# A change to a kernel

A Trainium2 kernel in raw Bass. Each change is traced through the code before it is run; then its result is given, and at the end why.

## The inputs

From the reference program:

~~~python
kernel_name = 'mk_conv_preact_d1_conv_nchw128_225164'
_drawn_inputs = setup_inputs
def setup_inputs(seed: int = 0):
    np.random.seed(seed)
    _w = jnp.asarray
    def _rec_inputs():
        import jax
        import jax.numpy as jnp
        _gk = jax.random.key(seed)
        x = -0.0002091 + 1 * jax.random.normal(jax.random.fold_in(_gk, 1), (64, 128, 56, 56), jnp.float32)
        return x
    x = _rec_inputs()
    def _L0_conv_setup():
        import jax, jax.numpy as jnp
        import numpy as np
        BN_EPS = 1e-05
        def binary_activation(x):
            out_fwd = jnp.sign(x)
            m1 = (x < -1.0).astype(x.dtype)
            m2 = (x < 0.0).astype(x.dtype)
            m3 = (x < 1.0).astype(x.dtype)
            out1 = -1.0 * m1 + (x * x + 2.0 * x) * (1.0 - m1)
            out2 = out1 * m2 + (-x * x + 2.0 * x) * (1.0 - m2)
            out3 = out2 * m3 + 1.0 * (1.0 - m3)
            return jax.lax.stop_gradient(out_fwd - out3) + out3
        def binary_conv3x3(x, w, stride=1):
            scale = jax.lax.stop_gradient(jnp.mean(jnp.abs(w), axis=(1, 2, 3), keepdims=True))
            bw_no_grad = jax.lax.stop_gradient(scale * jnp.sign(w))
            cw = jnp.clip(w, -1.0, 1.0)
            bw = bw_no_grad - jax.lax.stop_gradient(cw) + cw
            return jax.lax.conv_general_dilated(x, bw, window_strides=(stride, stride), padding=[(1, 1), (1, 1)], dimension_numbers=('NCHW', 'OIHW', 'NCHW'))
        def batchnorm_inference(y, gamma, beta, mean, var):
            inv = gamma * jax.lax.rsqrt(var + BN_EPS)
            return y * inv[None, :, None, None] + (beta - mean * inv)[None, :, None, None]
        key = jax.random.key(seed)
        k1, k2, k3 = jax.random.split(key, 3)
        N, Cin, Cout, H, W = (64, 128, 128, 56, 56)
        x = jax.random.normal(k1, (N, Cin, H, W), dtype=jnp.float32)
        weight = jax.random.normal(k2, (Cout, Cin, 3, 3), dtype=jnp.float32) * 0.1
        gamma = jnp.ones((Cout,), dtype=jnp.float32)
        beta = jnp.zeros((Cout,), dtype=jnp.float32)
        bn_mean = jnp.zeros((Cout,), dtype=jnp.float32)
        bn_var = jax.random.uniform(k3, (Cout,), dtype=jnp.float32)
        return {'x': x, 'weight': weight, 'gamma': gamma, 'beta': beta, 'bn_mean': bn_mean, 'bn_var': bn_var}
    _L0_conv_all = _L0_conv_setup()
    _L0_conv_in = {k: v for k, v in _L0_conv_all.items() if k in ('weight', 'gamma', 'beta', 'bn_mean', 'bn_var', )}
    del _L0_conv_all
    return {
        "x": x,
        "L0_conv_weight": _L0_conv_in["weight"],
        "L0_conv_gamma": _L0_conv_in["gamma"],
        "L0_conv_beta": _L0_conv_in["beta"],
        "L0_conv_bn_mean": _L0_conv_in["bn_mean"],
        "L0_conv_bn_var": _L0_conv_in["bn_var"],
    }
def setup_inputs(seed=0):
    import zlib
    import numpy as np
    out = dict(_drawn_inputs(seed))
    spreads = {'L0_conv_gamma': (1.0, 0.2), 'L0_conv_beta': (0.0, 0.513), 'L0_conv_bn_mean': (0.0, 0.328)}
    factors = {}
    for name, (base, spread) in spreads.items():
        noise = np.random.default_rng([zlib.crc32(name.encode()), seed]).standard_normal(out[name].shape)
        drawn = base * np.exp(spread * noise) if base else spread * noise
        out[name] = jnp.asarray(drawn.astype(out[name].dtype))
    for name, factor in factors.items():
        out[name] = (out[name] * factor).astype(out[name].dtype)
    return out
~~~

## The kernel

This version passes the check below.

~~~python
from contextlib import ExitStack
import concourse.bass as bass
from concourse import mybir
F32 = mybir.dt.float32
F32R = mybir.dt.float32r
BF16 = mybir.dt.bfloat16
FP16 = mybir.dt.float16
FP8 = mybir.dt.float8e4
ALU = mybir.AluOpType
ACT = mybir.ActivationFunctionType
AX_X = mybir.AxisListType.X
GN_EPS = 1e-5
BN_EPS = 1e-5
GROUPS = 32
B = 3072.0
def gn_binary_conv_kernel(nc: bass.Bass, x: bass.AP, weight: bass.AP, gamma: bass.AP, beta: bass.AP,
                          bn_mean: bass.AP, bn_var: bass.AP, out: bass.AP):
    N, C, H, W = x.shape
    O, _, KH, KW = weight.shape
    assert C == 128 and O == 128 and KH == 3 and KW == 3 and H % 8 == 0 and N % 2 == 0
    CG = C // GROUPS
    HW = H * W
    TAPS = KH * KW
    TERMS = C * TAPS
    assert 2 * TERMS < B and TERMS * (B + 1) < 2 ** 24
    UNIT = 2.0 ** -20
    TICK = 2.0 ** -24
    assert TERMS < 2048 and B * UNIT / TICK < 65504
    P = N // 2
    NB = 6
    ROWS = 8
    CHUNK = ROWS * W
    CHUNKS = H // ROWS
    GR = [(0, 4), (4, 7)]
    G = len(GR)
    GRL = [(0, 2), (2, 4), (4, 6), (6, 7)]
    PKR = [(0, 28), (28, 56)]
    PKN = len(PKR)
    PKR0 = [(0, 9), (9, 25), (25, 56)]
    HALF = HW // 2
    PIECE0 = 392
    PIECE = 448
    DPIECES = HW // PIECE
    TUP = 2 * DPIECES
    TUP0 = 2 * (HW // PIECE0)
    JP = 2
    JN = HW // JP
    WP = W + 2
    TURNS = 4
    assert CHUNKS == 7 and CHUNK <= 512 and DPIECES * PIECE == HW and JP * JN == HW
    x_v = x.rearrange("n c h w -> n c (h w)")
    out_v = out.rearrange("n c h w -> n c (h w)")
    w_v = weight.rearrange("o c kh kw -> o (c kh kw)")
    taps = [(ky, kx) for ky in range(KH) for kx in range(KW)]
    def there(n):
        return 0 <= n < P
    def rows(n):
        return PKR0 if n == 0 else PKR
    def packs(n, p):
        return p + 1 if n == 0 else len(PKR0) + PKN * (n - 1) + p + 1
    def signs(n, h, p):
        first = 1 if h == 0 else len(PKR0)
        return min(p + 1, first) if n == 0 else first + PKN * (n - 1) + p + 1
    def landed(n):
        return 16 * (n // NB if n % NB == 0 else n // NB + 1)
    def groups(n):
        return GRL if n == P - 1 else GR
    def group_of(n, c):
        return [lo <= c < hi for lo, hi in groups(n)].index(True)
    with ExitStack() as ctx:
        def sb(name, shape, dt=F32):
            return ctx.enter_context(nc.sbuf_tensor(name, shape, dt))
        def psum(name, shape, dt=F32):
            return ctx.enter_context(nc.psum_tensor(name, shape, dt))
        def sem(name):
            return ctx.enter_context(nc.semaphore(name))
        xt = [sb(f"xt{i}", [C, 2, HW]) for i in range(NB)]
        s = sb("s", [C, 2, H, W], FP8)
        pk = [sb(f"pk{i}", [C, H + 2, WP], F32R) for i in range(2)]
        bot = sb("bot", [O, HW], FP16)
        junk = sb("junk", [C, HW], FP8)
        tuples = [sb(f"tuples{i}", [C, TUP, 3]) for i in range(2)]
        tuples_first = [sb(f"tuples_first{h}", [C, TUP0, 3]) for h in range(2)]
        chan_first = sb("chan_first", [C, 2, 3])
        chan = [sb(f"chan{i}", [C, 2, 3]) for i in range(2)]
        spread = sb("spread", [C, 2, CG, 3])
        group = [sb(f"group{i}", [C, 2, 2]) for i in range(2)]
        vare = sb("vare", [C, 2])
        rstd = sb("rstd", [C, 2])
        xscale = [sb(f"xscale{i}", [C, 2]) for i in range(2)]
        mr = sb("mr", [C, 2])
        xbias = [sb(f"xbias{i}", [C, 2]) for i in range(2)]
        ident = sb("ident", [C, C], BF16)
        negb = sb("negb", [C, C], FP16)
        same = sb("same", [C, GROUPS, CG])
        place = sb("place", [C, CG])
        halfneg = sb("halfneg", [C, 2])
        gneps = sb("gneps", [C, 2])
        one = sb("one", [C, 2])
        wraw = xt[NB - 1][:, 1, 0:C * TAPS]
        wsign = xt[NB - 1][:, 1, C * TAPS:C * TAPS * 3 // 2].bitcast(BF16).rearrange("o (c t) -> o c t", t=TAPS)
        wT = sb("wT", [C, TAPS, O], F32R)
        wsum = sb("wsum", [O, 1])
        bn = sb("bn", [O, 4])
        bnvare = sb("bnvare", [O, 1])
        bnr = sb("bnr", [O, 1])
        inv = sb("inv", [O, 1])
        minv = sb("minv", [O, 1])
        obias = sb("obias", [O, 2])
        wmean = sb("wmean", [O, 2])
        oscale = [sb(f"oscale{i}", [O, 1]) for i in range(2)]
        conv = psum("conv", [O, CHUNKS, 512])
        small = psum("small", [C, 512])
        x_loaded = [[sem(f"x_loaded{i}_{h}") for h in range(2)] for i in range(NB)]
        half_loaded = [[sem(f"half_loaded{h}_{i}") for i in range(2)] for h in range(2)]
        stored = [[sem(f"stored{i}_{h}") for h in range(2)] for i in range(NB)]
        w_loaded = sem("w_loaded")
        bn_loaded = sem("bn_loaded")
        pool_step = sem("pool_step")
        ident_ready = sem("ident_ready")
        same_ready = sem("same_ready")
        bn_ready = sem("bn_ready")
        w_signed = sem("w_signed")
        w_turned = sem("w_turned")
        w_ready = sem("w_ready")
        const_ready = sem("const_ready")
        place_ready = sem("place_ready")
        wmean_ready = sem("wmean_ready")
        oscale_ready = sem("oscale_ready")
        act_mean = sem("act_mean")
        act_square = sem("act_square")
        pieces_done = sem("pieces_done")
        first_pieces = sem("first_pieces")
        first_chan = sem("first_chan")
        first_spread = sem("first_spread")
        first_summed = sem("first_summed")
        chan_ready = sem("chan_ready")
        spread_ready = sem("spread_ready")
        summed = sem("summed")
        group_ready = sem("group_ready")
        vare_ready = sem("vare_ready")
        rstd_ready = sem("rstd_ready")
        mr_ready = sem("mr_ready")
        affine_ready = sem("affine_ready")
        signed = [sem(f"signed{h}") for h in range(2)]
        scaled = [sem(f"scaled{h}") for h in range(2)]
        packed = sem("packed")
        sums_done = sem("sums_done")
        bot_ready = sem("bot_ready")
        top_ready = sem("top_ready")
        top_done = sem("top_done")
        bot_done = sem("bot_done")
        block = ctx.enter_context(nc.Block())
        @block.sync
        def _(sp):
            def weights():
                sp.dma_start(wraw, w_v).then_inc(w_loaded, 16)
            def load(n, h):
                b = n % NB
                if n >= NB:
                    sp.wait_ge(stored[b][h], 16 * (n // NB))
                elif n == NB - 1 and h == 1:
                    sp.wait_ge(w_signed, 2)
                    sp.wait_ge(w_turned, 1)
                if n == 0:
                    for i in range(2):
                        sp.dma_start(xt[0][:, h, i * HALF:(i + 1) * HALF], x_v[h, :, i * HALF:(i + 1) * HALF])\
                            .then_inc(half_loaded[h][i], 16)
                else:
                    sp.dma_start(xt[b][:, h, :], x_v[2 * n + h]).then_inc(x_loaded[b][h], 16)
            def store_first(n):
                sp.wait_ge(top_done, G * (n + 1))
                sp.dma_start(out_v[2 * n], xt[n % NB][:, 0, :]).then_inc(stored[n % NB][0], 16)
            def store_second(n):
                sp.wait_ge(bot_done, G * (n + 1))
                sp.dma_start(out_v[2 * n + 1], xt[n % NB][:, 1, :]).then_inc(stored[n % NB][1], 16)
            def store_first_group(n, g):
                lo, hi = groups(n)[g][0] * CHUNK, groups(n)[g][1] * CHUNK
                sp.wait_ge(top_done, G * n + g + 1)
                sp.dma_start(out_v[2 * n, :, lo:hi], xt[n % NB][:, 0, lo:hi]).then_inc(stored[n % NB][0], 16)
            def store_second_group(n, g):
                lo, hi = groups(n)[g][0] * CHUNK, groups(n)[g][1] * CHUNK
                sp.wait_ge(bot_done, G * n + g + 1)
                sp.dma_start(out_v[2 * n + 1, :, lo:hi], xt[n % NB][:, 1, lo:hi]).then_inc(stored[n % NB][1], 16)
            weights()
            for n in range(NB):
                load(n, 0)
                load(n, 1)
            for n in range(-1, P - 1, 2):
                for m in (n, n + 1):
                    if 0 <= m < P - 2:
                        store_first(m)
                        store_second(m)
                for m in (n + NB, n + NB + 1):
                    if NB <= m < P:
                        load(m, 0)
                        load(m, 1)
            for g in range(G):
                store_first_group(P - 2, g)
                store_second_group(P - 2, g)
            for g in range(2):
                store_first_group(P - 1, g)
                store_second_group(P - 1, g)
            for g in range(2, len(GRL)):
                store_second_group(P - 1, g)
                store_first_group(P - 1, g)
            for b in range(NB):
                for h in range(2):
                    last = (P - 1 - b) // NB * NB + b
                    sp.wait_ge(stored[b][h], 16 * (last // NB + (len(groups(last)) if last >= P - 2 else 1)))
        @block.gpsimd
        def _(pool):
            count = [0]
            def chain(ins):
                count[0] += 1
                ins.then_inc(pool_step, 1)
                pool.wait_ge(pool_step, count[0])
            chain(pool.memset(ident[:, :], 0.0))
            pool.affine_select(out=ident[:, :], in_=ident[:, :], compare_op=ALU.not_equal, fill=1.0, base=0,
                               pattern=[[-1, C]], channel_multiplier=1).then_inc(ident_ready, 1)
            chain(pool.memset(same[:, :, :], 1.0))
            chain(pool.affine_select(out=same[:, :, :], in_=same[:, :, :], compare_op=ALU.is_ge, fill=0.0, base=0,
                                     pattern=[[-CG, GROUPS], [0, CG]], channel_multiplier=1))
            pool.affine_select(out=same[:, :, :], in_=same[:, :, :], compare_op=ALU.is_ge, fill=0.0, base=CG - 1,
                               pattern=[[CG, GROUPS], [0, CG]], channel_multiplier=-1).then_inc(same_ready, 1)
            chain(pool.memset(halfneg[:, :], -0.5))
            chain(pool.memset(gneps[:, :], GN_EPS))
            chain(pool.memset(one[:, :], 1.0))
            def normalization():
                pool.wait_ge(bn_loaded, 64)
                chain(pool.tensor_scalar(bnvare[:, :], bn[:, 3:4], BN_EPS, None, ALU.add))
                chain(pool.tensor_tensor(bnr[:, :], bnvare[:, :], halfneg[:, 0:1], ALU.pow))
                chain(pool.tensor_tensor(inv[:, :], bnr[:, :], bn[:, 0:1], ALU.mult))
                chain(pool.tensor_tensor(minv[:, :], inv[:, :], bn[:, 2:3], ALU.mult))
                chain(pool.tensor_tensor(obias[:, 0:1], bn[:, 1:2], minv[:, :], ALU.subtract))
                pool.tensor_tensor(obias[:, 1:2], bn[:, 1:2], minv[:, :], ALU.subtract).then_inc(bn_ready, 1)
                pool.wait_ge(bn_ready, 1)
            def parameters(n):
                pool.wait_ge(group_ready, 2 * (n + 1))
                pool.tensor_tensor(vare[:, :], group[n % 2][:, :, 1], gneps[:, :], ALU.add).then_inc(vare_ready, 1)
                pool.wait_ge(vare_ready, n + 1)
                pool.tensor_tensor(rstd[:, :], vare[:, :], halfneg[:, :], ALU.pow).then_inc(rstd_ready, 1)
                pool.wait_ge(rstd_ready, n + 1)
                pool.tensor_tensor(mr[:, :], group[n % 2][:, :, 0], rstd[:, :], ALU.mult).then_inc(mr_ready, 1)
                pool.tensor_tensor(xscale[n % 2][:, :], rstd[:, :], one[:, :], ALU.add).then_inc(affine_ready, 1)
                pool.wait_ge(mr_ready, n + 1)
                pool.tensor_tensor(xbias[n % 2][:, :], obias[:, :], mr[:, :], ALU.subtract).then_inc(affine_ready, 1)
                pool.wait_ge(affine_ready, 2 * (n + 1))
            def scale(n, h, q):
                pool.wait_ge(signed[h], signs(n, h, len(rows(n)) - 1))
                if h == 1 and q == JP - 1 and there(n + 1):
                    pool.wait_ge(packed, packs(n + 1, 0))
                part = xt[n % NB][:, h, q * JN:(q + 1) * JN]
                pool.tensor_scalar(part, part, xscale[n % 2][:, h:h + 1], xbias[n % 2][:, h:h + 1], ALU.mult, ALU.add)\
                    .then_inc(scaled[h], 1)
            def spread_first(h):
                pool.wait_ge(first_chan, h + 1)
                pool.tensor_tensor(spread[:, h, :, :], chan_first[:, h, :].unsqueeze(1).to_broadcast([C, CG, 3]),
                                   place[:, :].unsqueeze(2).to_broadcast([C, CG, 3]), ALU.mult)\
                    .then_inc(first_spread, 1)
            def spread_out(n):
                if n == 1:
                    pool.wait_ge(first_summed, 2)
                else:
                    pool.wait_ge(summed, n - 1)
                pool.wait_ge(act_square, n)
                pool.wait_ge(chan_ready, n)
                pool.tensor_tensor(spread[:, :, :, :], chan[n % 2][:, :, :].unsqueeze(2).to_broadcast([C, 2, CG, 3]),
                                   place[:, :].unsqueeze(1).unsqueeze(3).to_broadcast([C, 2, CG, 3]), ALU.mult)\
                    .then_inc(spread_ready, 1)
            pool.wait_ge(place_ready, 1)
            spread_first(0)
            spread_first(1)
            normalization()
            parameters(0)
            spread_out(1)
            scale(0, 1, 0)
            scale(0, 0, 0)
            scale(0, 0, 1)
            spread_out(2)
            scale(0, 1, 1)
            parameters(1)
            scale(1, 0, 0)
            scale(1, 0, 1)
            scale(1, 1, 0)
            spread_out(3)
            scale(1, 1, 1)
            parameters(2)
            for n in range(2, P):
                if n == P - 2:
                    parameters(n + 1)
                scale(n, 0, 0)
                scale(n, 0, 1)
                scale(n, 1, 0)
                scale(n, 1, 1)
                if there(n + 2):
                    spread_out(n + 2)
                if n < P - 2:
                    parameters(n + 1)
        @block.scalar
        def _(act):
            for i, vec in enumerate((gamma, beta, bn_mean, bn_var)):
                act.dma_start(bn[:, i:i + 1], vec.rearrange("(c a) -> c a", a=1)).then_inc(bn_loaded, 16)
            def weights():
                act.wait_ge(w_loaded, 16)
                act.activation(wsign.rearrange("o c t -> o (c t)"), wraw, ACT.Sign).then_inc(w_signed, 1)
                act.activation(wraw, wraw, ACT.Abs, accum_out=wsum[:, :]).then_inc(w_signed, 1)
                act.wait_ge(w_turned, 1)
                for t in range(0, TAPS, TURNS):
                    m = min(TURNS, TAPS - t)
                    act.activation(wT[:, t:t + m, :].rearrange("c t o -> c (t o)"),
                                   conv[:, t // TURNS, :].bitcast(BF16)[:, 0:m * O], ACT.Copy, scale=UNIT)\
                        .then_inc(w_ready, 1)
            def mean(n):
                b = n % NB
                if n >= 3:
                    act.wait_ge(spread_ready, n - 2)
                if n >= 2:
                    act.wait_ge(act_square, n - 1)
                act.wait_ge(x_loaded[b][0], landed(n))
                act.activation(junk[:, :], xt[b][:, 0, :], ACT.Copy, saturate=False, scale=1.0 / HW,
                               accum_out=chan[n % 2][:, 0, 1:2]).then_inc(act_mean, 1)
            def squares(n):
                act.wait_ge(act_mean, n)
                act.activation(junk[:, :], xt[n % NB][:, 0, :], ACT.Square, saturate=False, scale=-1.0,
                               bias=chan[n % 2][:, 0, 1:2], accum_out=chan[n % 2][:, 0, 2:3]).then_inc(act_square, 1)
            def sign(n, h, p):
                act.wait_ge(group_ready, 2 * n + h + 1)
                if n >= 1:
                    act.wait_ge(packed, packs(n - 1, len(rows(n - 1)) - 1))
                lo, hi = (0, H) if n == 0 and h == 0 else rows(n)[p]
                act.activation(s[:, h, lo:hi, :].rearrange("c h w -> c (h w)"), xt[n % NB][:, h, lo * W:hi * W], ACT.Sign,
                               saturate=False, scale=-1.0, bias=group[n % 2][:, h, 0:1]).then_inc(signed[h], 1)
            def signs_of(n, p):
                sign(n, 0, p)
                sign(n, 1, p)
            def second(n, g):
                lo, hi = groups(n)[g]
                act.wait_ge(sums_done, G * n + g + 1)
                if n >= 1:
                    before = G * (n - 1) + group_of(n - 1, lo) + 1
                    act.wait_ge(bot_done, before)
                    act.wait_ge(top_ready, before)
                act.activation(bot[:, lo * CHUNK:hi * CHUNK].rearrange("o (q m) -> o q m", q=hi - lo),
                               conv[:, lo:hi, 0:CHUNK], ACT.Copy, scale=TICK / (B * UNIT)).then_inc(bot_ready, 1)
            act.wait_ge(const_ready, 1)
            weights()
            sign(0, 0, 0)
            mean(1)
            sign(0, 1, 0)
            sign(0, 1, 1)
            squares(1)
            sign(0, 1, 2)
            mean(2)
            squares(2)
            signs_of(1, 0)
            second(0, 0)
            second(0, 1)
            sign(1, 0, 1)
            mean(3)
            sign(1, 1, 1)
            squares(3)
            signs_of(2, 0)
            second(1, 0)
            signs_of(2, 1)
            second(1, 1)
            mean(4)
            signs_of(3, 0)
            second(2, 0)
            squares(4)
            signs_of(3, 1)
            second(2, 1)
            mean(5)
            signs_of(4, 0)
            for n in range(3, P):
                second(n, 0)
                if there(n + 2):
                    squares(n + 2)
                if there(n + 1):
                    signs_of(n + 1, 1)
                for g in range(1, len(groups(n))):
                    second(n, g)
                if there(n + 3):
                    mean(n + 3)
                if there(n + 2):
                    signs_of(n + 2, 0)
        @block.tensor
        def _(pe):
            pe.wait_ge(ident_ready, 1)
            pe.wait_ge(w_signed, 1)
            for t in range(TAPS):
                turned = conv[:, t // TURNS, :].bitcast(BF16)[:, (t % TURNS) * O:(t % TURNS + 1) * O]
                last = pe.transpose(turned, wsign[:, :, t], ident[:, :])
            last.then_inc(w_turned, 1)
            pe.wait_ge(same_ready, 1)
            pe.wait_ge(const_ready, 2)
            def sum_first(h):
                pe.wait_ge(first_spread, h + 1)
                if h == 1:
                    pe.wait_ge(group_ready, 1)
                pe.matmul(small[:, h * CG * 3:(h + 1) * CG * 3], same[:, :, :].rearrange("c g k -> c (g k)"),
                          spread[:, h, :, :].rearrange("c k j -> c (k j)"), start=True, stop=True)\
                    .then_inc(first_summed, 1)
            def sum_group(n):
                pe.wait_ge(spread_ready, n)
                pe.wait_ge(group_ready, 2 * n)
                pe.matmul(small[:, 0:2 * CG * 3], same[:, :, :].rearrange("c g k -> c (g k)"),
                          spread[:, :, :, :].rearrange("c i k j -> c (i k j)"), start=True, stop=True)\
                    .then_inc(summed, 1)
            def sums(n, c):
                g = group_of(n, c)
                need = [hi >= min(H, ROWS * (c + 1) + 1) for lo, hi in rows(n)].index(True)
                pe.wait_ge(packed, packs(n, need))
                if n >= 1:
                    pe.wait_ge(top_done, G * (n - 1) + group_of(n - 1, c) + 1)
                for t in range(TAPS):
                    ky, kx = taps[t]
                    last = pe.matmul(conv[:, c, 0:CHUNK], wT[:, t, :],
                                     pk[n % 2][:, c * ROWS + ky:(c + 1) * ROWS + ky, kx:kx + W],
                                     start=(t == 0), stop=(t == TAPS - 1))
                if c + 1 == groups(n)[g][1]:
                    last.then_inc(sums_done, 1)
            def take_out(n, g):
                pe.wait_ge(bot_ready, G * n + g + 1)
                for c in range(*groups(n)[g]):
                    last = pe.matmul(conv[:, c, 0:CHUNK], negb[:, :], bot[:, c * CHUNK:(c + 1) * CHUNK],
                                     start=False, stop=True, skip_group_check=True)
                last.then_inc(top_ready, 1)
            sum_first(0)
            sum_first(1)
            pe.wait_ge(w_ready, (TAPS + TURNS - 1) // TURNS)
            for n in range(P + 1):
                if there(n):
                    sums(n, 0)
                    if n != 2:
                        sums(n, 1)
                if n == P:
                    for g in range(2, len(GRL)):
                        take_out(n - 1, g)
                elif n >= 2:
                    take_out(n - 1, 1)
                if there(n):
                    if n == 2:
                        sums(n, 1)
                    sums(n, 2)
                    if n == P - 1:
                        take_out(n, 0)
                    sums(n, 3)
                    if n == 0:
                        sum_group(1)
                    sums(n, 4)
                    if n >= 2:
                        take_out(n, 1 if n == P - 1 else 0)
                    sums(n, 5)
                    if n == 1:
                        take_out(n, 0)
                        sum_group(3)
                    sums(n, 6)
                    if n == 0:
                        take_out(0, 0)
                        take_out(0, 1)
                        sum_group(2)
                if n >= 2 and there(n + 2):
                    sum_group(n + 2)
        @block.vector
        def _(dve):
            for b in range(2):
                dve.memset(pk[b][:, 0:1, :].bitcast(F32), 0.0)
                dve.memset(pk[b][:, H + 1:H + 2, :].bitcast(F32), 0.0)
                dve.memset(pk[b][:, 1:H + 1, 0:1].bitcast(F32), 0.0)
                dve.memset(pk[b][:, 1:H + 1, WP - 1:WP].bitcast(F32), 0.0)
                dve.memset(chan[b][:, 0, 0:1], float(HW))
                dve.memset(chan[b][:, 1, 0:1], 1.0)
                last = dve.memset(chan_first[:, b, 0:1], 1.0)
            last.then_inc(const_ready, 1)
            dve.wait_ge(ident_ready, 1)
            dve.tensor_scalar(negb[:, :], ident[:, :], -B * UNIT / TICK, None, ALU.mult).then_inc(const_ready, 1)
            dve.tensor_reduce(place[:, :], ident[:, :].rearrange("c (g k) -> c k g", k=CG), AX_X, ALU.add)\
                .then_inc(place_ready, 1)
            dve.wait_ge(place_ready, 1)
            def normalization():
                dve.wait_ge(w_signed, 2)
                for i, step in enumerate((UNIT, TICK)):
                    last = dve.tensor_scalar(wmean[:, i:i + 1], wsum[:, :], -1.0 / (TERMS * step), None, ALU.mult)
                last.then_inc(wmean_ready, 1)
                dve.wait_ge(wmean_ready, 1)
                dve.wait_ge(bn_ready, 1)
                for i in range(2):
                    last = dve.tensor_tensor(oscale[i][:, :], wmean[:, i:i + 1], inv[:, :], ALU.mult)
                last.then_inc(oscale_ready, 1)
                dve.wait_ge(oscale_ready, 1)
            def pieces_first(h):
                for i in range(HW // PIECE0):
                    if i * PIECE0 % HALF == 0:
                        dve.wait_ge(half_loaded[h][i * PIECE0 // HALF], 16)
                    last = dve.bn_stats(tuples_first[h][:, 2 * i:2 * i + 2, :].rearrange("c k j -> c (k j)"),
                                        xt[0][:, h, i * PIECE0:(i + 1) * PIECE0])
                last.then_inc(first_pieces, 1)
                dve.wait_ge(first_pieces, h + 1)
                dve.bn_aggr(chan_first[:, h, 1:3], tuples_first[h][:, :, :].rearrange("c k j -> c (k j)"))\
                    .then_inc(first_chan, 1)
            def group_mean_first(h):
                dve.wait_ge(first_summed, h + 1)
                dve.bn_aggr(group[0][:, h, :], small[:, h * CG * 3:(h + 1) * CG * 3]).then_inc(group_ready, 1)
            def pieces(n):
                b = n % NB
                dve.wait_ge(x_loaded[b][1], landed(n))
                for i in range(DPIECES):
                    last = dve.bn_stats(tuples[n % 2][:, 2 * i:2 * i + 2, :].rearrange("c k j -> c (k j)"),
                                        xt[b][:, 1, i * PIECE:(i + 1) * PIECE])
                last.then_inc(pieces_done, 1)
            def channel_tuples(n):
                dve.wait_ge(pieces_done, n)
                dve.bn_aggr(chan[n % 2][:, 1, 1:3], tuples[n % 2][:, :, :].rearrange("c k j -> c (k j)"))\
                    .then_inc(chan_ready, 1)
            def group_mean(n):
                if n >= 2:
                    for h in range(2):
                        dve.wait_ge(signed[h], signs(n - 2, h, len(rows(n - 2)) - 1))
                    dve.wait_ge(affine_ready, 2 * (n - 1))
                dve.wait_ge(summed, n)
                for h in range(2):
                    dve.bn_aggr(group[n % 2][:, h, :], small[:, h * CG * 3:(h + 1) * CG * 3]).then_inc(group_ready, 1)
            def pack(n, p):
                for h in range(2):
                    dve.wait_ge(signed[h], signs(n, h, p))
                if n >= 2:
                    dve.wait_ge(sums_done, G * (n - 1))
                lo, hi = rows(n)[p]
                dve.scalar_tensor_tensor(out=pk[n % 2][:, 1 + lo:1 + hi, 1:1 + W], in0=s[:, 1, lo:hi, :], scalar=B,
                                         in1=s[:, 0, lo:hi, :], op0=ALU.mult, op1=ALU.add).then_inc(packed, 1)
            def finish_first(n, g):
                lo, hi = groups(n)[g]
                dve.wait_ge(scaled[0], JP * (n + 1))
                dve.wait_ge(top_ready, G * n + g + 1)
                part = xt[n % NB][:, 0, lo * CHUNK:hi * CHUNK].rearrange("o (q m) -> o q m", q=hi - lo)
                dve.scalar_tensor_tensor(out=part, in0=conv[:, lo:hi, 0:CHUNK], scalar=oscale[0][:, 0:1], in1=part,
                                         op0=ALU.mult, op1=ALU.add).then_inc(top_done, 1)
            def finish_second(n, g):
                lo, hi = groups(n)[g][0] * CHUNK, groups(n)[g][1] * CHUNK
                dve.wait_ge(scaled[1], JP * (n + 1))
                dve.wait_ge(bot_ready, G * n + g + 1)
                part = xt[n % NB][:, 1, lo:hi]
                dve.scalar_tensor_tensor(out=part, in0=bot[:, lo:hi], scalar=oscale[1][:, 0:1], in1=part,
                                         op0=ALU.mult, op1=ALU.add).then_inc(bot_done, 1)
            pieces_first(0)
            group_mean_first(0)
            pieces_first(1)
            group_mean_first(1)
            pack(0, 0)
            pack(0, 1)
            pieces(1)
            pack(0, 2)
            normalization()
            channel_tuples(1)
            group_mean(1)
            pieces(2)
            pack(1, 0)
            channel_tuples(2)
            finish_first(0, 0)
            pieces(3)
            group_mean(2)
            pack(1, 1)
            channel_tuples(3)
            finish_first(0, 1)
            finish_second(0, 0)
            finish_second(0, 1)
            pack(2, 0)
            for n in range(1, P):
                finish_first(n, 0)
                finish_second(n, 0)
                if n == P - 1:
                    finish_first(n, 1)
                    finish_second(n, 1)
                    for g in range(2, len(GRL)):
                        finish_second(n, g)
                        finish_first(n, g)
                else:
                    pack(n + 1, 1)
                    if there(n + 2):
                        group_mean(n + 2)
                    finish_second(n, 1)
                    finish_first(n, 1)
                if there(n + 3):
                    pieces(n + 3)
                    channel_tuples(n + 3)
                if there(n + 2):
                    pack(n + 2, 0)
_INS = ['x', 'L0_conv_weight', 'L0_conv_gamma', 'L0_conv_beta', 'L0_conv_bn_mean', 'L0_conv_bn_var']
_OUTS = [((64, 128, 56, 56), 'float32')]
def kernel(**inputs):
    import numpy as _np
    import concourse.bacc as _bacc
    from concourse import mybir as _mybir
    from concourse.bass_utils import run_bass_kernel_spmd as _run
    nc = _bacc.Bacc("TRN2", target_bir_lowering=False, num_devices=1)
    arrays, args = {}, []
    for name in _INS:
        a = _np.ascontiguousarray(inputs[name])
        arrays[f"in_{name}_dram"] = a
        args.append(nc.dram_tensor(f"in_{name}_dram", a.shape, _mybir.dt.from_np(a.dtype), kind="ExternalInput").ap())
    for i, (shape, dtype) in enumerate(_OUTS):
        dt = _mybir.dt.from_np(_np.dtype(dtype))
        args.append(nc.dram_tensor(f"out_{i}_dram", shape, dt, kind="ExternalOutput").ap())
    gn_binary_conv_kernel(nc, *args)
    r = _run(nc, [arrays], core_ids=[0])
    got = tuple(r.results[0][f"out_{i}_dram"] for i in range(len(_OUTS)))
    return got[0]
~~~

## The check

Each version is built for the chip and then run in the instruction-level simulator with its race detector on. The run must end, and the outputs must be finite and agree with the reference within bounds. A version can fail by a data race, a semaphore race, a deadlock, NaN or inf, wrong values, a read of memory that it has not written, or a refusal by the build. The simulator fills memory that was never written with NaN and refuses most reads of bytes that still belong to an earlier tile. The race detector takes semaphore waits and drains, with what follows from them, as order. Queue order serves between TensorE's matmuls and transposes, except in the row-tile case below; on another engine it does not order a compute instruction's write after an earlier compute instruction's read, whatever the distance. It also counts as data races, when nothing orders them, two engines on one PSUM bank and 32-partition quadrant, reads included; two matmuls from different row tiles of one tiling mode into one bank and quadrant; and two Pool instructions in which different Q7 cores both read or both write the same 16 partitions, the cores being counted from each operand's start partition. A wait on an engine's compute instruction covers its earlier compute instructions. Most reads of SBUF or PSUM bytes last written under another tensor's name are refused, padding included.

## Change 1, to the kernel above

~~~diff
--- before.py
+++ after.py
@@ -144,6 +144,7 @@
         affine_ready = sem("affine_ready")
         signed = [sem(f"signed{h}") for h in range(2)]
         scaled = [sem(f"scaled{h}") for h in range(2)]
+        last_scaled = [sem(f"last_scaled{h}") for h in range(2)]
         packed = sem("packed")
         sums_done = sem("sums_done")
         bot_ready = sem("bot_ready")
@@ -287,9 +288,11 @@
             scale(1, 1, 1)
             parameters(2)
             for n in range(2, P):
+                if n == P - 1:
+                    continue
+                scale(n, 0, 0)
                 if n == P - 2:
                     parameters(n + 1)
-                scale(n, 0, 0)
                 scale(n, 0, 1)
                 scale(n, 1, 0)
                 scale(n, 1, 1)
@@ -334,6 +337,13 @@
             def signs_of(n, p):
                 sign(n, 0, p)
                 sign(n, 1, p)
+            def scale_last(h):
+                n = P - 1
+                act.wait_ge(affine_ready, 2 * P)
+                for q in range(JP):
+                    part = xt[n % NB][:, h, q * JN:(q + 1) * JN]
+                    act.activation(part, part, ACT.Identity, saturate=False, scale=xscale[n % 2][:, h:h + 1],
+                                   bias=xbias[n % 2][:, h:h + 1]).then_inc(last_scaled[h], 1)
             def second(n, g):
                 lo, hi = groups(n)[g]
                 act.wait_ge(sums_done, G * n + g + 1)
@@ -378,8 +388,14 @@
                     squares(n + 2)
                 if there(n + 1):
                     signs_of(n + 1, 1)
+                if n == P - 1:
+                    act.wait_ge(signed[1], signs(n, 1, PKN - 1))
+                    scale_last(1)
                 for g in range(1, len(groups(n))):
                     second(n, g)
+                if n == P - 2:
+                    act.wait_ge(signed[0], signs(n + 1, 0, PKN - 1))
+                    scale_last(0)
                 if there(n + 3):
                     mean(n + 3)
                 if there(n + 2):
@@ -531,14 +547,20 @@
                                          in1=s[:, 0, lo:hi, :], op0=ALU.mult, op1=ALU.add).then_inc(packed, 1)
             def finish_first(n, g):
                 lo, hi = groups(n)[g]
-                dve.wait_ge(scaled[0], JP * (n + 1))
+                if n == P - 1:
+                    dve.wait_ge(last_scaled[0], JP)
+                else:
+                    dve.wait_ge(scaled[0], JP * (n + 1))
                 dve.wait_ge(top_ready, G * n + g + 1)
                 part = xt[n % NB][:, 0, lo * CHUNK:hi * CHUNK].rearrange("o (q m) -> o q m", q=hi - lo)
                 dve.scalar_tensor_tensor(out=part, in0=conv[:, lo:hi, 0:CHUNK], scalar=oscale[0][:, 0:1], in1=part,
                                          op0=ALU.mult, op1=ALU.add).then_inc(top_done, 1)
             def finish_second(n, g):
                 lo, hi = groups(n)[g][0] * CHUNK, groups(n)[g][1] * CHUNK
-                dve.wait_ge(scaled[1], JP * (n + 1))
+                if n == P - 1:
+                    dve.wait_ge(last_scaled[1], JP)
+                else:
+                    dve.wait_ge(scaled[1], JP * (n + 1))
                 dve.wait_ge(bot_ready, G * n + g + 1)
                 part = xt[n % NB][:, 1, lo:hi]
                 dve.scalar_tensor_tensor(out=part, in0=bot[:, lo:hi], scalar=oscale[1][:, 0:1], in1=part,
~~~

### Trace

1. The hunks, in order.
 - Two semaphores `last_scaled0` and `last_scaled1` are added.
 - Pool loop: trip `n == P - 1` is skipped, and for `n == P - 2`, `parameters(n + 1)` moves behind `scale(n, 0, 0)`. It touches `xt`, `xscale`, `xbias`, `scaled`, `affine_ready`.
 - ACT: new `scale_last(h)`, two in-place Identity activations on `xt[(P-1)%NB][:, h]`.
 - ACT loop: `scale_last(1)` in trip P-1 between `second(n, 0)` and the later groups; `scale_last(0)` in trip P-2 after `second(n, 1)`.
 - DVE: `finish_first` and `finish_second` wait on `last_scaled[h]` instead of `scaled[h]` for the last pair.

2. Numbers. N=64, so P=32, NB=6, G=2, JP=2, JN=1568. The last pair is n=31, in `xt[1]`, with `xscale[1]`, `xbias[1]`, `group[1]`. No SBUF or PSUM is added. The two semaphores join a list short of the 256 on the core, of which some are reserved.

3. Pool trips. n=2 to 29: unchanged. n=30: `scale(30,0,0)`, `parameters(31)`, then three scales; `there(32)` is false. n=31: the skipped trip held only four scales, since `there(33)` is false and 31 < 30 is false. So exactly four `scale(31, ...)` leave. `scaled[h]` now ends at 2·31=62. The remaining waits on it are `JP * (n + 1)` with n at most 30, so at most 62. No wait asks for 64.

4. Does the move of `parameters(31)` open a WAR on `xscale[1]` and `xbias[1]`, last read by `scale(29,1,1)` on Pool? Queue order on Pool does not serve for that. `parameters(31)` waits `group_ready` 64, which comes from DVE `group_mean(31)` in DVE trip n=29. That stands after `finish_second(29, 0)`, which waited `scaled[1]` ≥ 60, the increment of `scale(29,1,1)`. A wait on an engine's compute instruction covers its earlier compute instructions, so the `scale(29,0,q)` reads are covered too. Closed. `scale(30,0,0)` uses `xscale[0]` and `xbias[0]`, which `parameters(31)` does not write. `vare`, `rstd` and `mr` were last read in `parameters(30)`, whose `affine_ready` wait of 62 covers those reads.

5. Operands of the activation: in and out are fp32 SBUF [128, 1568], and scale and bias are [128,1] fp32 SBUF pointers. The Trainium skill's ScalarE page allows scale and bias as per-partition pointers and computes func(scale·in+bias) by one fused multiply-add, with identity in every table set. That is the same affine as Pool's `mult` then `add`, up to rounding. Input and output coincide exactly, element for element, and the two q parts are disjoint: 0..1567 and 1568..3135.

6. Who writes `xscale[1]`, `xbias[1]` before ACT reads them? `act.wait_ge(affine_ready, 2 * P)` is 64. Each `parameters` call adds two, and n=0..31 gives exactly 64. The last increment needs both final writes, so no partial count satisfies it. No later Pool write touches them.

7. `scale_last(0)` overwrites `xt[1][:, 0]`. Earlier readers are `mean(31)`, `squares(31)`, `sign(31,0,0)`, `sign(31,0,1)`, all on ACT, where a write after a read needs a wait. The wait is `signed[0]` ≥ `signs(31,0,1)` = 1+2·30+1+1 = 63. Increments: one for n=0 and two for each of 31 pairs, 63 in all, so it demands the very last sign. `sign(31,0,1)` is issued by `signs_of(n + 1, 1)` in trip n=30, before this wait. `mean(31)` (trip 28) and `squares(31)` (trip 29) are earlier ACT instructions, covered.

8. `scale_last(1)` overwrites `xt[1][:, 1]`. The wait is `signed[1]` ≥ 3+60+2 = 65; increments total 3+62=65. The signs were issued in trips 29 and 30, before trip 31. The other reader is DVE `pieces(31)`. Its order runs: `pieces_done` 31, `bn_aggr` with `chan_ready` 31, Pool `spread_out(31)`, PE `summed`, DVE `group_mean(31)`, `group_ready` 64, Pool `affine_ready` 64, ACT. Closed. The load of `x[63]` is ordered by `x_loaded[1][1]` in `pieces(31)` along the same chain; the load of half 0 by `mean(31)`'s wait on ACT.

9. DVE side. `finish_first(31, g)` reads and rewrites `xt[1][:, 0]`; it waits `last_scaled[0]` ≥ 2, which needs both halves. `finish_second(31, g)` waits `last_scaled[1]` ≥ 2. Each semaphore has exactly two increments, both from ACT, and no clear, so no mixed increments can meet the wait. The stores then follow `top_done` and `bot_done` as before.

10. Could a deadlock appear from ACT doing more? In trip 30, after `second(30,1)`, ACT waits for `affine_ready` 64. That needs Pool `scale(30,0,0)`, which waits `signed[0]` ≥ `signs(30,0,1)` = 61, issued by ACT in trip 29. It also needs `group_ready` 64 from DVE trip 29. DVE in trip 29 reaches `group_mean(31)` after `finish_first(29,0)`, `finish_second(29,0)` and `pack(30,1)`. These need `second(29,0)`, the signs of pair 30, and PE work of pair 29, all without anything from ACT's later part. No cycle.

11. Trip 31 on ACT: `second(31,0)` waits `sums_done` 63, and `bot_done` and `top_ready` at 61, which come from pair 30, finished with `scaled` 62. Then `scale_last(1)` has its waits already reachable. Then `second(31,1)`, again with before=61. DVE `finish_first(31,0)` needs `last_scaled[0]`, issued in trip 30, and `top_ready` 63. PE `take_out(31,0)` needs `bot_ready` 63 from `second(31,0)`, ahead of `scale_last(1)`. DVE `finish_second(31,0)` needs `last_scaled[1]`, whose producers depend on no DVE step of pair 31. For g=1..3, `second` waits on PE sums, which wait on `top_done` of pair 30, at most 62. No cycle.

12. Does a lost Pool wait carry an order for others? The removed waits are Pool's on `signed[h]` for n=31; ACT has the equivalents. The `packed` wait in `scale` needs `there(n+1)`, false at 31. DVE's remaining waits on `top_ready` and `bot_ready` guard `conv` and `bot` as before; neither buffer's order passed through `scaled`.

13. Weighing: every count matches and every new write has an ordering wait. The riskiest new access is ACT's in-place write of `xt[1][:, 1]`, read earlier by DVE `bn_stats`; `act.wait_ge(affine_ready, 2 * P)` with `signed[1]` ≥ 65 closes it. The remaining doubt is small and lies in how the builder takes the Identity form with a pointer scale. The forecast is a pass.

Verdict before the run: it passes the check (chance of passing: 93 in 100).

### Result

The version passed the check.

## Why change 1 passed

A near version failed with a semaphore race:

~~~text
SemaphoreRace: Activation (I-1911) increments semaphore 158:scaled0 from 62 to 63 and is not ordered after DVE (I-5955)'s wait for it >= 62, which can be met by Pool (I-1082) (incremented it to 62) and also by this update: on hardware the wait may pass after either.
~~~

From that version to this one:

~~~diff
--- before.py
+++ after.py
@@ -145,4 +145,5 @@
         signed = [sem(f"signed{h}") for h in range(2)]
         scaled = [sem(f"scaled{h}") for h in range(2)]
+        last_scaled = [sem(f"last_scaled{h}") for h in range(2)]
         packed = sem("packed")
         sums_done = sem("sums_done")
@@ -343,5 +344,5 @@
                     part = xt[n % NB][:, h, q * JN:(q + 1) * JN]
                     act.activation(part, part, ACT.Identity, saturate=False, scale=xscale[n % 2][:, h:h + 1],
-                                   bias=xbias[n % 2][:, h:h + 1]).then_inc(scaled[h], 1)
+                                   bias=xbias[n % 2][:, h:h + 1]).then_inc(last_scaled[h], 1)
             def second(n, g):
                 lo, hi = groups(n)[g]
@@ -547,5 +548,8 @@
             def finish_first(n, g):
                 lo, hi = groups(n)[g]
-                dve.wait_ge(scaled[0], JP * (n + 1))
+                if n == P - 1:
+                    dve.wait_ge(last_scaled[0], JP)
+                else:
+                    dve.wait_ge(scaled[0], JP * (n + 1))
                 dve.wait_ge(top_ready, G * n + g + 1)
                 part = xt[n % NB][:, 0, lo * CHUNK:hi * CHUNK].rearrange("o (q m) -> o q m", q=hi - lo)
@@ -554,5 +558,8 @@
             def finish_second(n, g):
                 lo, hi = groups(n)[g][0] * CHUNK, groups(n)[g][1] * CHUNK
-                dve.wait_ge(scaled[1], JP * (n + 1))
+                if n == P - 1:
+                    dve.wait_ge(last_scaled[1], JP)
+                else:
+                    dve.wait_ge(scaled[1], JP * (n + 1))
                 dve.wait_ge(bot_ready, G * n + g + 1)
                 part = xt[n % NB][:, 1, lo:hi]
~~~

The easiest place to break is the completion count. `scale_last(0)` runs after `second(30, 1)` and waits on `affine_ready` 64 and `signed[0]` 63. Nothing orders it after DVE's `finish_first(30, g)` wait for `scaled[0]` ≥ 62. `parameters(31)` is issued before `scale(30, 0, 1)`, so `affine_ready` 64 does not cover Pool's last increment either.

The near version used `.then_inc(scaled[h], 1)` there. Its message names Activation raising `scaled0` from 62 to 63, unordered with DVE's wait for 62, which Pool's increment also meets. The numbers fit pair 30's wait. With the two engines reversed, ACT could supply the 62nd count while Pool still rewrites the second half of `xt[0][:, 0, :]` (not run).

Here `.then_inc(last_scaled[h], 1)` leaves Pool alone on `scaled[h]`, ending at 62. `dve.wait_ge(last_scaled[0], JP)`, and its twin for half 1, need both ACT increments. The rule, from the message and the check: no increment from elsewhere that is ordered neither after a wait nor after the increments the wait counts may be able to meet it.

The data stay ordered: `act.wait_ge(affine_ready, 2 * P)` follows `group_mean(31)` on DVE, hence `pieces(31)`, and the `signed` waits of 63 and 65 cover ACT's own reads.

On a chip. No chip run of this version is shown, and a pass in the simulator leaves that open.

The trace in hindsight. The forecast was right. Step 9 decided it: each new semaphore has two increments, both from ACT, so no other engine's count can meet the wait; step 3 adds that `scaled[h]` ends at 62.

Step 11 is false where it says the producers of `last_scaled[1]` "depend on no DVE step of pair 31". They need `affine_ready` 64, hence `group_ready` 64 from `group_mean(31)`, and `pieces(31)` before it. Those run in DVE trips 29 and 28, ahead of `finish_second(31, 0)`, so there is still no cycle.

The pass settles step 13's doubt about how the builder takes Identity with a pointer scale.

To carry over. When the last trips of a loop move to another engine, check whether the new engine's increments on the old semaphore can meet an earlier trip's wait. If nothing orders them after that wait or after the increments it counts, they need such an order, or a semaphore of their own with the consumers' thresholds recounted.
